# A change to a kernel

A Trainium2 kernel in raw Bass. Each change is traced through the code before it is run; then its result is given, and at the end why.

## The inputs

From the reference program:

~~~python
kernel_name = 'mk_xattn_ffn_d4_seqx_r4_22c72f'
~~~

The reference program's inputs, by name, type and shape:

~~~text
x: float32 [8, 256, 256]
ctx_768: float32 [8, 256, 192]
mask_BxS2_bf1: bool [8, 256]
L0_xattn_Wq: float32 [256, 256]
L0_xattn_Wk: float32 [192, 256]
L0_xattn_Wv: float32 [192, 256]
L0_xattn_Wo: float32 [256, 256]
L0_ffn_Wr: float32 [256, 8]
L0_ffn_W1: float32 [8, 256, 1024]
L0_ffn_W2: float32 [8, 1024, 256]
L1_xattn_Wv: float32 [128, 256]
L1_xattn_bv: float32 [128]
L1_xattn_Wt: float32 [128, 192]
L1_xattn_bt: float32 [128]
L1_ffn_wqkv: float32 [2, 256, 1536]
L1_ffn_q_scale: float32 [2, 64]
L1_ffn_k_scale: float32 [2, 64]
L1_ffn_wo: float32 [2, 512, 256]
L1_ffn_ln_g: float32 [2, 256]
L1_ffn_ln_b: float32 [2, 256]
L1_ffn_w1: float32 [2, 256, 1364]
L1_ffn_b1: float32 [2, 1364]
L1_ffn_w2: float32 [2, 682, 256]
L1_ffn_b2: float32 [2, 256]
L2_xattn_Wq: float32 [256, 256]
L2_xattn_bq: float32 [256]
L2_xattn_Wk: float32 [192, 256]
L2_xattn_bk: float32 [256]
L2_xattn_Wv: float32 [192, 256]
L2_xattn_bv: float32 [256]
L2_xattn_Wo: float32 [256, 256]
L2_xattn_bo: float32 [256]
L2_xattn_scale: float32 [1]
L2_ffn_Wg: float32 [256, 8]
L2_ffn_W1: float32 [8, 256, 1024]
L2_ffn_b1: float32 [8, 1024]
L2_ffn_W2: float32 [8, 1024, 256]
L2_ffn_b2: float32 [8, 256]
L2_ffn_Ws1: float32 [256, 1024]
L2_ffn_bs1: float32 [1024]
L2_ffn_Ws2: float32 [1024, 256]
L2_ffn_bs2: float32 [256]
L3_xattn_Wq: float32 [256, 256]
L3_xattn_Wk: float32 [192, 256]
L3_xattn_Wv: float32 [192, 256]
L3_xattn_Wo: float32 [256, 256]
L3_xattn_bo: float32 [256]
L3_ffn_router_weight: float32 [16, 256]
L3_ffn_router_bias: float32 [16]
L3_ffn_w_gate: float32 [16, 128, 256]
L3_ffn_w_up: float32 [16, 128, 256]
L3_ffn_w_down: float32 [16, 256, 128]
~~~

## The kernel

This version passes the check below. Parts that the changes do not touch are left out, as marked.

~~~python
from contextlib import ExitStack
import numpy as np
import concourse.bass as bass
from concourse import mybir
F32 = mybir.dt.float32
BF16 = mybir.dt.bfloat16
F32R = mybir.dt.float32r
U8, U32, I32 = mybir.dt.uint8, mybir.dt.uint32, mybir.dt.int32
ALU = mybir.AluOpType
ACT = mybir.ActivationFunctionType
AX_X = mybir.AxisListType.X
ds = bass.ds
P = 128
B, S, D = 8, 256, 256
T = B * S
NT = T // P
KD = D // P
DC = 192
KC = [P, DC - P]
GROUP = 512
NG = T // GROUP
TPG = GROUP // P
EPS = 1e-5
HUGE = 1e30
HEADS, HD, SLOT = 16, 16, 32
E, FF = 8, 1024
FC = FF // P
# ... lines 28 to 31 left out
DEPTH, LH, LD, WIN = 2, 8, 64, 128
INNER = LH * LD
HID = int(D * 4 * 2 / 3)
HC_FF = -(-HID // P)
HPAD = HC_FF * P
# ... lines 37 to 50 left out
    def __init__(self, sem, base):
        self.sem, self.base = sem, base
    def __call__(self, n):
        return self.sem, self.base + n
    def spent(self, n):
        self.base += n
class Steps:
    def __init__(self, count, i=0, per=0):
        self.count, self.at, self.n = count, i * per, 0
# ... lines 60 to 69 left out
        self.nc, self.ctx, self.dram, self.counts, self.tensors = nc, ctx, dram, {}, 0
# ... lines 71 to 74 left out
        self.xT = self.sb("xn_T", [P, KD, T])
# ... lines 76 to 80 left out
        self.ones = self.sb("ones", [P, P])
        self.half = self.sb("pow_half", [P, 2, P])
        self.zero = self.sb("zero", [P, 1, D])
        self.ps = ctx.enter_context(nc.psum_tensor("ps", [P, 8, 512], F32))
    def sb(self, name, shape, dt=F32, ctx=None):
        self.tensors += 1
        return (ctx or self.ctx).enter_context(self.nc.sbuf_tensor(f"{name}_{self.tensors}", shape, dt))
    def sig(self, name):
        return self.counts[name]
# ... lines 90 to 93 left out
        def _(dve):
            for name in SIGNALS:
                if name != "set_up":
                    dve.sem_inc(c.sig(name).sem, START)
        @block.sync
        def _(sp):
            for name, dst in (("x", c.x), ("ctxT", c.ctxT), ("ident", c.eye)):
                sp.dma_start(dst[:], c.dram[name]).then_inc(loaded.sem, 16)
            sp.wait_ge(*set_up(4))
            rows = c.dram["rows_in"][0:SLOT_ROWS].rearrange("(a p) d -> p a d", p=P)
            sp.dma_start(rows, c.zero[:].to_broadcast([P, SLOT_ROWS // P, D])).then_inc(c.sig("scratch_zeroed").sem, 16)
            sp.wait_ge(*loaded(48))
        @block.gpsimd
        def _(pool):
            nc.gpsimd.memset(c.ones[:], 1.0).then_inc(set_up.sem, 1)
            nc.gpsimd.memset(c.half[:, 0], 0.5).then_inc(set_up.sem, 1)
            nc.gpsimd.memset(c.half[:, 1], -0.5).then_inc(set_up.sem, 1)
            nc.gpsimd.memset(c.zero[:], 0.0).then_inc(set_up.sem, 1)
            pool.sem_inc(set_up.sem, START)
            pool.wait_ge(*set_up(4))
# ... lines 114 to 119 left out
        def _(sp):
            sp.dma_start(c.dram["out"], c.x[:]).then_inc(stored.sem, 16)
            sp.wait_ge(*stored(16))
# ... lines 123 to 129 left out
    def __init__(self, c, sb, shape):
        self.nc = c.nc
        self.sum, self.diff, self.square, self.scaled, self.mean, self.total = (
            sb("mo_" + n, shape) for n in ("sum", "diff", "square", "scaled", "mean", "total"))
# ... lines 134 to 143 left out
    nc, ctx = c.nc, ExitStack()
    stepped, variance, powered = c.sig("dve_step"), c.sig("variance"), c.sig("powered")
    normed, turned, put = c.sig("normed"), c.sig("turned"), c.sig("xT_put")
    RING = 4
    count = [0]
    with ctx:
        def sb(name, shape):
            return c.sb("ln_" + name, shape, ctx=ctx)
        rstd, var = sb("rstd", [P, NT]), sb("var", [P, NT])
        moments = Moments(c, sb, [P, NT])
        block = ctx.enter_context(nc.Block(no_gpsimd_drain=True))
# ... lines 155 to 170 left out
        def _(pool):
            for n, (lo, hi) in enumerate(NORM_GROUPS):
                pool.wait_ge(*variance(n + 1))
                nc.gpsimd.tensor_tensor(rstd[:, lo:hi], var[:, lo:hi], c.half[:, 1, lo:hi], ALU.pow
                                        ).then_inc(powered.sem, 1)
            pool.wait_ge(*powered(len(NORM_GROUPS)))
        if fetch:
            @block.sync
            def _(sp):
                fetch(sp)
        if transposed:
            @block.tensor
            def _(pe):
                for t in range(NT):
                    if t >= RING:
                        pe.wait_ge(*put(t - RING + 1))
                    pe.wait_ge(*normed(t + 1))
                    for k in range(KD):
                        ins = nc.tensor.transpose(c.ps[:, t % RING, k * P:(k + 1) * P], c.xn[:, t, k * P:(k + 1) * P],
                                                  c.ident[:])
                    ins.then_inc(turned.sem, 1)
            @block.scalar
            def _(act):
                for t in range(NT):
                    act.wait_ge(*turned(t + 1))
                    nc.scalar.copy(c.xT[:, :, t * P:(t + 1) * P],
                                   c.ps[:, t % RING, 0:D].rearrange("p (k t) -> p k t", k=KD)).then_inc(put.sem, 1)
    stepped.spent(count[0])
    for sgn, n in ((variance, len(NORM_GROUPS)), (powered, len(NORM_GROUPS)), (normed, NT)):
# ... lines 200 to 203 left out
def shifted_norm_phase(c, z, zstats, w_in, affine, fetch):
    nc, ctx = c.nc, ExitStack()
# ... lines 206 to 209 left out
    normed, turned, put = c.sig("normed"), c.sig("turned"), c.sig("xT_put")
    RING, H = 4, D // 2
# ... lines 212 to 214 left out
        def sb(name, shape):
            return c.sb("sn_" + name, shape, ctx=ctx)
        half, var = sb("half", [P, 2, NT, 2]), sb("var", [P, NT])
        mr, up, first = sb("mr", [P, 2, NT]), sb("up", [P, 2, NT]), sb("first", [1, B])
        zn = sb("zn", [P, NT, D])
        by_half, by_row = Moments(c, lambda n, s: sb("h" + n, s), [P, NT, 2]), Moments(c, sb, [P, NT])
        block = ctx.enter_context(nc.Block(no_gpsimd_drain=True))
# ... lines 222 to 251 left out
        def _(pool):
            for n, (lo, hi) in enumerate(NORM_GROUPS):
                pool.wait_ge(*variance(n + 1))
                nc.gpsimd.tensor_tensor(mr[:, 1, lo:hi], var[:, lo:hi], c.half[:, 1, lo:hi], ALU.pow
                                        ).then_inc(powered.sem, 1)
            pool.wait_ge(*powered(len(NORM_GROUPS)))
        @block.sync
        def _(sp):
            fetch(sp)
# ... lines 261 to 302 left out
    for sgn, n in ((halves, 1), (shifted, 1), (variance, len(NORM_GROUPS)), (powered, len(NORM_GROUPS)),
                   (raised, len(NORM_GROUPS)), (raised_put, len(NORM_GROUPS)), (normed, NT), (turned, NT), (put, NT),
                   (first_set, 1), (first_made, 1)):
        sgn.spent(n)
def xattn_phase(c, tag, masked=False, scale=0.25, biased=False, scale_in=False):
    nc, ctx, dram = c.nc, ExitStack(), c.dram
# ... lines 309 to 312 left out
    (loaded, mstep, k_proj, k_put, k_rest, q_proj, q_put, q_rest, stepped, variance, powered, normed, turned, x_put, v_proj, v_put, scored, max_put, max_turned, topped, scored_T, exped, weighed, o_put, o_turned, inverted, o_normed, on_turned, on_put, y_done, y_added, bias_added) = (
        c.sig(n) for n in names)
# ... lines 315 to 319 left out
    PAIRS, HALF, CH, HPCH, SLOTS = HEADS // 2, HEADS // 2, 4, 4, 8
# ... lines 321 to 325 left out
    MAX_AT = ROWS_M
    ROWS_S = ROWS_M + 1
    K_LOADS = 6 + 2 * masked
    with ctx:
        def sb(name, shape, dt=F32):
            return c.sb("xa_" + name, shape, dt, ctx)
# ... lines 332 to 352 left out
        block = ctx.enter_context(nc.Block(no_gpsimd_drain=True))
# ... lines 354 to 438 left out
        def _(pe):
# ... lines 440 to 466 left out
            def project_values(b):
# ... lines 468 to 471 left out
                for kt in range(2):
                    at = b * S + kt * P
# ... lines 474 to 611 left out
        def _(act):
# ... lines 613 to 646 left out
            def top_queries(b, half):
                act.wait_ge(*max_sent[half](16 * b + 16))
                for j in range(2):
                    at = 64 * j + MAX_AT
# ... lines 651 to 668 left out
            for j in range(2):
                at = 64 * j + MAX_AT
# ... lines 671 to 724 left out
        def _(dve):
            bank = c.ps[:, W_BANK].rearrange("p (c t) -> p c t", c=KD)
            chain = Steps(stepped)
            def find_moments(n):
# ... lines 729 to 733 left out
                st, at = c.stats[:, lo:hi], (slice(None), slice(lo, hi))
# ... lines 735 to 782 left out
            def maximum(b, h):
                half, col = h // HALF, 4 * (h % 2) + h % HALF // 2
# ... lines 785 to 800 left out
            def add(b):
                dve.wait_ge(*y_done(b + 1))
# ... lines 803 to 851 left out
    for sgn in (variance, powered):
# ... lines 853 to 856 left out
    for sgn in (k_sent, q_sent):
# ... lines 858 to 860 left out
    for par in range(2):
# ... lines 862 to 864 left out
    for sgn, n in ((k_proj, 1), (k_put, 1), (k_rest, 1), (q_proj, 1), (q_put, 1), (q_rest, 1),
                   (normed, 1), (turned, 1), (x_put, 1), (v_proj, 1), (v_put, 1), (scored, HEADS),
                   (max_put, HEADS), (max_turned, 2), (topped, 2), (scored_T, HEADS), (exped, HEADS), (weighed, CH),
                   (o_put, CH), (o_turned, 2), (inverted, 2), (o_normed, 2), (on_turned, 1), (on_put, 1), (y_done, 1),
                   (y_added, 1)):
# ... lines 870 to 889 left out
        ins = nc.tensor.transpose(c.ps[:, lg_bank, t * n:(t + 1) * n], lgT[0:n, t * P:(t + 1) * P],
                                  c.ident[0:n, 0:n])
    ins.then_inc(made.sem, 1)
def softmax_router(c, tag, top, weights, slots, rows_back, firsts, passed=None, shared=None):
    nc, ctx = c.nc, ExitStack()
    loaded, made, copied, step_s = c.sig("weights_in"), c.sig("logits"), c.sig("logitsT_put"), c.sig("dve_step")
    shifted, exped, chosen, counted = c.sig("shifted"), c.sig("exped"), c.sig("chosen"), c.sig("counted")
    with ctx:
        def sb(name, shape):
            return c.sb("ro_" + name, shape, F32, ctx)
        wr, lgT, tri = sb("wr", [P, KD, E]), sb("lgT", [P, T]), sb("tri", [P, E, E])
        upto, edges, own_row = sb("upto", [P, P]), sb("edges", [P, NT - 1]), sb("own_row", [P, NT])
        v, pr, hot = sb("v", [P, NT, E]), sb("pr", [P, NT, E]), sb("hot", [P, 2, NT, E])
        gt, eq, rank = sb("gt", [P, NT, E, E]), sb("eq", [P, NT, E, E]), sb("rank", [P, NT, E])
        m, s = sb("m", [P, NT]), sb("s", [P, NT])
        before, run = sb("before", [P, 2, NT, E]), sb("run", [P, NT, E])
        kept, spare, place = sb("kept", [P, NT]), sb("spare", [P, NT]), sb("place", [P, 2, NT])
        total, over = sb("total", [P, E]), sb("over", [P, E, NT - 1])
        n_tiles, first, less = sb("n_tiles", [P, E]), sb("first", [P, E]), sb("less", [P, E, E])
        count = [0]
        def fetch(sp):
            sp.dma_start(wr[:], c.dram[tag + "wr"]).then_inc(loaded.sem, 16)
            sp.dma_start(upto[:], c.dram["upto"]).then_inc(loaded.sem, 16)
            sp.dma_start(own_row[:], c.dram["own_row"]).then_inc(loaded.sem, 16)
            for dst, name in ((tri, "tri8"), (edges, "tile_edges")):
                sp.dma_start(dst[:], c.dram[name].partition_broadcast(P)).then_inc(loaded.sem, 16)
            if shared:
                shared.fetch(sp)
        norm_phase(c, fetch=fetch)
        block = ctx.enter_context(nc.Block(no_gpsimd_drain=True))
        @block.tensor
# ... lines 921 to 937 stand in the diff
            act.wait_ge(*shifted(1))
            nc.scalar.activation(pr[:].rearrange("p t e -> p (t e)"), v[:].rearrange("p t e -> p (t e)"),
# ... lines 940 to 945 stand in the diff
            per_token = [P, NT, E]
            dve.wait_ge(*made(NG + 1))
            dve.wait_ge(*loaded(80))
            lg = c.ps[:, 6, 0:NT * E].rearrange("p (t e) -> p t e", e=E)
# ... lines 950 to 960 left out
            ins.then_inc(chosen.sem, 1)
            dve.wait_ge(*counted(1))
# ... lines 963 to 1011 left out
            if shared:
                shared.add(dve, 0)
            count[0] = step.n
    step_s.spent(count[0])
    loaded.spent(80)
    made.spent(NG + 1)
    copied.spent(NG)
    for sgn in (shifted, exped, chosen, counted):
# ... lines 1020 to 1026 stand in the diff
    assert parts % 2 == 0
# ... lines 1028 to 1034 stand in the diff
            pool.wait_ge(*zeroed(16))
            for t in range(NT):
# ... lines 1037 to 1047 stand in the diff
            with sp.Fori(0, parts // 2) as i:
                for s in range(2):
# ... lines 1050 to 1063 stand in the diff
                    pe.wait_ge(*put(2 * i + s - 1))
                    for a in range(PART):
                        for k in range(KD):
                            ins = nc.tensor.transpose(c.ps[:, 6 * s + a // 2, (a % 2 * KD + k) * P:(a % 2 * KD + k + 1) * P],
                                                      xg[:, s, a, k * P:(k + 1) * P], c.ident[:])
                    ins.then_inc(turned.sem, 1)
        @block.scalar
# ... lines 1071 to 1076 stand in the diff
                    act.wait_ge(*turned(2 * i + s + 1))
                    nc.scalar.copy(xgT[:, ds((2 * i + s) * PART, PART)].rearrange("p a k t -> p (a k t)"),
                                   c.ps[:, 6 * s:6 * s + 2].rearrange("p b n -> p (b n)")).then_inc(put.sem, 1)
        @block.vector
# ... lines 1081 to 1086 stand in the diff
                    xt = c.x[:, ds(t, 1)].squeeze(1)
                    nc.vector.scalar_tensor_tensor(xt, c.xn[:, ds(t, 1)].squeeze(1), passed[:, ds(t, 1)], xt, ALU.mult,
                                                   ALU.add).then_inc(passing.sem, 1)
    sent.spent(16 * top * NT)
    turned.spent(parts)
    put.spent(parts)
    for par in range(2):
        in_par[par].spent(16 * (parts // 2))
    if shared:
        shared.spent()
# ... lines 1097 to 1138 stand in the diff
            dve.wait_ge(*self.y_done(TPG * g + tt + 1))
# ... lines 1140 to 1151 stand in the diff
    nc, ctx, first = c.nc, ExitStack(), tag == "L0f_"
    top = 1 if first else 2
    tiles = tile_count(top)
    loads = 2 if first else 4
    QUART = NT // 4
    w_in, h_done, h_put = [c.sig("even_expert_in"), c.sig("odd_expert_in")], c.sig("h_done"), c.sig("h_put")
    y_done, y_put, summed = c.sig("y_done"), c.sig("y_put"), c.sig("y_added")
    out_stored, back = c.sig("tile_stored"), [c.sig(f"quarter{q}_back") for q in range(4)]
    with ctx:
        weights = c.sb("weights", [P, top, NT], ctx=ctx)
        slots, rows_back = (c.sb(n, [P, top, NT], U32, ctx) for n in ("slots", "rows_back"))
        firsts = c.sb("firsts", [1, E + 1], I32, ctx)
# ... lines 1164 to 1184 stand in the diff
            return xgT[:, ds(n, 1)].squeeze(1)
        def experts(eng, body, after=None, pairs=(0, E // 2)):
            with eng.Fori(*pairs) as i:
                for par in range(2):
# ... lines 1189 to 1195 left out
        def for_spare_tiles(eng, signals):
            used = eng.value_load(firsts[0:1, E:E + 1], min_val=0, max_val=tiles)
            with eng.Fori(used, tiles):
                for sgn, n in signals:
                    eng.wait_ge(*sgn(used * n))
                    eng.sem_inc(sgn.sem, n)
        @block.sync
        def _(sp):
            def store(n, par, pair, spare=False):
                if not spare:
                    sp.wait_ge(*y_put(n + 1))
# ... lines 1207 to 1211 left out
            experts(sp, store, None, (E // 2 - 1, E // 2))
            with sp.Fori(sp.value_load(firsts[0:1, E:E + 1], min_val=0, max_val=tiles), tiles) as n:
                store(n, 0, 0, spare=True)
        @block.tensor
        def _(pe):
# ... lines 1217 to 1251 stand in the diff
                if first:
                    nc.vector.tensor_copy(y, c.ps[:, 4, 0:D]).then_inc(y_put.sem, 1)
# ... lines 1254 to 1260 stand in the diff
                xt = c.x[:, t]
                for n in range(top):
                    got = xgT[:, t].rearrange("p k t -> p (k t)") if n else c.xn[:, t]
                    if n:
                        dve.wait_ge(*summed(top * t + n))
                    nc.vector.scalar_tensor_tensor(xt, got, weights[:, n, t:t + 1], xt, ALU.mult, ALU.add
                                                   ).then_inc(summed.sem, 1)
                dve.wait_ge(*summed(top * t + top))
# ... lines 1269 to 1274 stand in the diff
                    got = xgT[:, t].rearrange("p k t -> p (k t)") if n else c.xn[:, t]
                    nc.gpsimd.indirect_dma_start(got, None, c.dram["rows_out"][0:tiles * P],
                                                 bass.IndirectOffsetOnAxis(rows_back[:, n, t:t + 1], 0)
                                                 ).then_inc(back[t // QUART].sem, 16)
            for q in range(4):
                pool.wait_ge(*back[q](16 * top * QUART))
    for par in range(2):
# ... lines 1282 to 1289 stand in the diff
    summed.spent(top * NT)
def grouped_router(c, cw, x_lead, x_less, first):
    nc, ctx = c.nc, ExitStack()
    loaded, made, copied, step_s = c.sig("weights_in"), c.sig("logits"), c.sig("logitsT_put"), c.sig("dve_step")
    scored, lead_put, rest_put = c.sig("exped"), c.sig("x_lead_put"), c.sig("x_rest_put")
    n, per = E3, E3 // NGRP3
    with ctx:
        def sb(name, shape):
            return c.sb("gr_" + name, shape, F32, ctx)
        wr, lgT = sb("wr", [P, KD, n]), sb("lgT", [P, T])
        tri4, tri16, bias = sb("tri4", [P, per, per]), sb("tri16", [P, n, n]), sb("bias", [P, 1, n])
        score, choice, hot = sb("score", [P, NT, n]), sb("choice", [P, NT, n]), sb("hot", [P, NT, n])
        gt, eq, rank = sb("gt", [P, NT, n, n]), sb("eq", [P, NT, n, n]), sb("rank", [P, NT, n])
        gs, grank, s = sb("gs", [P, NT, NGRP3]), sb("grank", [P, NT, NGRP3]), sb("s", [P, NT])
        block = ctx.enter_context(nc.Block(no_gpsimd_drain=True))
        count = [0]
        @block.sync
        def _(sp):
            sp.dma_start(wr[:], c.dram["L3f_wr"]).then_inc(loaded.sem, 16)
            sp.dma_start(tri4[:], c.dram["tri4"].partition_broadcast(P)).then_inc(loaded.sem, 16)
            sp.dma_start(tri16[:], c.dram["tri16"].partition_broadcast(P)).then_inc(loaded.sem, 16)
            sp.dma_start(bias[:], c.dram["L3f_bias"].partition_broadcast(P)).then_inc(loaded.sem, 16)
            first["sync"](sp)
        @block.tensor
        def _(pe):
            pe.wait_ge(*loaded(64))
            logits_on_pe(c, pe, wr, lgT, n, made, copied)
            pe.wait_ge(*rest_put(NG))
            first["tensor"](pe)
        @block.scalar
        def _(act):
            for g in range(NG):
                act.wait_ge(*made(g + 1))
                nc.scalar.copy(lgT[0:n, g * GROUP:(g + 1) * GROUP], c.ps[0:n, g % 2, :]).then_inc(copied.sem, 1)
# ... lines 1324 to 1326 left out
            for g in range(NG):
                nc.scalar.copy(x_lead[:, :, g * GROUP:(g + 1) * GROUP], c.xT[:, :, g * GROUP:(g + 1) * GROUP]
                               ).then_inc(lead_put.sem, 1)
            first["scalar"](act)
        @block.gpsimd
        def _(pool):
            for g in range(NG):
                cols = slice(g * GROUP, (g + 1) * GROUP)
                pool.wait_ge(*lead_put(g + 1))
                nc.gpsimd.tensor_tensor(x_less[:, :, cols], c.xT[:, :, cols],
                                        x_lead[:, :, cols].bitcast(F32), ALU.subtract).then_inc(rest_put.sem, 1)
            pool.wait_ge(*rest_put(NG))
            first["gpsimd"](pool)
# ... lines 1340 to 1386 left out
def grouped_experts(c):
    nc, ctx = c.nc, ExitStack()
    w_in = [c.sig("even_expert_in"), c.sig("odd_expert_in")]
    w_lead, w_rest, h_done, gated = c.sig("w_lead_put"), c.sig("w_rest_put"), c.sig("h_done"), c.sig("gated")
    h_put, h_lead, h_rest = c.sig("h_put"), c.sig("h_lead_put"), c.sig("h_rest_put")
    y_done, y_added = c.sig("y_done"), c.sig("y_added")
    UP = KD * I3
    WE = 2 * UP + D
    with ctx:
        cw = c.sb("cw", [P, NT, E3], ctx=ctx)
        xh, xl = (c.sb("ge_" + n, [P, KD, T], F32R, ctx) for n in ("xh", "xl"))
        w = c.sb("ge_w", [P, 2, WE], ctx=ctx)
        wh, wl = (c.sb("ge_" + n, [P, 2, WE], F32R, ctx) for n in ("wh", "wl"))
        def load_two(sp):
            for e in range(2):
                sp.dma_start(w[:, e], c.dram["L3f_w"][e]).then_inc(w_in[e].sem, 16)
        def rise(pe, e, par, g):
            n = e * NG + g
            pe.wait_ge(*h_put(n - 1))
            pe.wait_ge(*w_rest(e + 1))
            cols = slice(g * GROUP, (g + 1) * GROUP)
            for m in range(2):
                for a, (wp, xp) in enumerate(((wh, xh), (wh, xl), (wl, xh))):
                    for k in range(KD):
                        at = m * UP + k * I3
                        ins = nc.tensor.matmul(c.ps[:, 2 * (g % 2) + m, :], wp[:, par, at:at + I3], xp[:, k, cols],
                                               start=(a == 0 and k == 0), stop=(a == 2 and k == KD - 1))
            ins.then_inc(h_done.sem, 1)
        def lead(act, e, par, pair):
# ... lines 1416 to 1419 left out
        def rest(pool, e, par):
            pool.wait_ge(*w_lead(e + 1))
            nc.gpsimd.tensor_tensor(wl[:, par], w[:, par], wh[:, par].bitcast(F32), ALU.subtract
                                    ).then_inc(w_rest.sem, 1)
            if isinstance(e, int) and e == 0:
                pool.wait_ge(*w_rest(1))
# ... lines 1426 to 1429 left out
        hh, hl = (c.sb("ge_" + n, [P, 2, GROUP], F32R, ctx) for n in ("hh", "hl"))
        block = ctx.enter_context(nc.Block(no_gpsimd_drain=True))
# ... lines 1432 to 1443 left out
        def _(sp):
            with sp.Fori(0, E3 // 2 - 1) as i:
                for par in range(2):
                    e = 2 * i + par
                    sp.wait_ge(*w_rest(e + 1))
                    sp.dma_start(w[:, par], c.dram["L3f_w"][ds(e + 2, 1)].squeeze(0)).then_inc(w_in[par].sem, 16)
# ... lines 1450 to 1482 left out
        def _(pool):
            def expert(e, par, more):
                for g in range(NG):
                    pool.wait_ge(*h_lead(e * NG + g + 1))
                    nc.gpsimd.tensor_tensor(hl[:, g % 2], h[:, g % 2], hh[:, g % 2].bitcast(F32), ALU.subtract
                                            ).then_inc(h_rest.sem, 1)
                    if g == 1 and more:
                        rest(pool, e + 1, 1 - par)
            experts(pool, expert)
            pool.wait_ge(*h_rest(NG * E3))
# ... lines 1493 to 1512 left out
    for sgn in w_in:
        sgn.spent(16 * E3 // 2)
    for sgn in (w_lead, w_rest):
        sgn.spent(E3)
    for sgn in (h_done, gated, h_put, h_lead, h_rest):
# ... lines 1518 to 1520 left out
def similarity_phase(c):
    nc, ctx = c.nc, ExitStack()
# ... lines 1523 to 1525 left out
    with ctx:
        def sb(name, shape):
            return c.sb("si_" + name, shape, F32, ctx)
# ... lines 1529 to 1532 left out
        block = ctx.enter_context(nc.Block(no_gpsimd_drain=True))
        H = B // 2
        @block.sync
        def _(sp):
            sp.dma_start(w[:], c.dram["L1x_w"]).then_inc(loaded.sem, 16)
            sp.dma_start(b[:], c.dram["L1x_b"]).then_inc(loaded.sem, 16)
# ... lines 1539 to 1569 left out
        def _(act):
            act.wait_ge(*loaded(32))
            with act.Fori(0, H) as i:
                for s in range(2):
                    act.wait_ge(*projected(2 * i + s + 1))
                    for side in range(2):
                        part = c.ps[:, s, side * S:(side + 1) * S]
                        nc.scalar.activation(vt[:, s, side], part, ACT.Identity, bias=b[:, side:side + 1])
                        ins = nc.scalar.activation(sq[:, s, side * S:(side + 1) * S], part, ACT.Square,
                                                   bias=b[:, side:side + 1])
# ... lines 1580 to 1600 left out
    for sgn in (projected, squared, summed, rooted, dotted, added):
        sgn.spent(B)
def local_projections(c, d, z, qT, kT, v, t1, t2, wqkv, w_in, fetch):
    nc, ctx, dram = c.nc, ExitStack(), c.dram
# ... lines 1605 to 1609 left out
    HALF = LD // 2
    with ctx:
        def sb(name, shape):
            return c.sb("lp_" + name, shape, F32, ctx)
# ... lines 1614 to 1618 left out
        block = ctx.enter_context(nc.Block(no_gpsimd_drain=True))
        SETUP = 6
        @block.sync
        def _(sp):
            sp.dma_start(gain[:], dram["L1f_gain"][d].partition_broadcast(P)).then_inc(loaded.sem, 16)
            sp.dma_start(rope[:], dram["rope"]).then_inc(loaded.sem, 16)
            fetch(sp)
# ... lines 1626 to 1776 left out
    for sgn, n in ((z_staged, 1), (h_turned, 1), (h_put, 1), (qkv_done, 2), (squared, 2), (v_put, 2), (summed, 2),
                   (rooted, 2), (lengthed, 2), (q_rot, 2), (k_rot, 2), (qk_turned, 4), (qk_put, 4)):
        sgn.spent(B * n)
def local_weighing(c, d, z, zstats, qT, kT, v, wo, mask, w, w_in):
    nc, ctx, dram = c.nc, ExitStack(), c.dram
# ... lines 1782 to 1784 left out
     weighed, o_put, y_done, added) = (c.sig(n) for n in names)
# ... lines 1786 to 1788 left out
        def sb(name, shape, dt=F32):
            return c.sb("lw_" + name, shape, dt, ctx)
# ... lines 1791 to 1796 left out
        block = ctx.enter_context(nc.Block(no_gpsimd_drain=True))
# ... lines 1798 to 1804 left out
        def _(sp):
            sp.dma_start(w[:], dram["L1f_w1"][d]).then_inc(w_in.sem, 16)
# ... lines 1807 to 1967 left out
    for sgn, n in ((q_staged, HC), (v_staged, 1), (scored, LH), (topped, LH), (negated, LH), (exped, LH),
                   (inverted, LH), (p_normed, LH), (p_turned, LH), (p_put, LH), (weighed, LH // 2), (o_put, 2),
                   (y_done, 1), (added, 2)):
# ... lines 1971 to 1984 left out
    nc, ctx, dram = c.nc, ExitStack(), c.dram
    loaded, affine_in, joined = c.sig("weights_in"), c.sig("affine_in"), c.sig("x_joined")
    h_done, gated, h_put = c.sig("h_done"), c.sig("gated"), c.sig("h_put")
    y_done, added = c.sig("y_done"), c.sig("y_added")
    with ctx:
        def sb(name, shape):
            return c.sb("lf_" + name, shape, F32, ctx)
        w2 = sb("w2", [P, HC_FF, D])
        b1, b2, affine = sb("b1", [P, 2, HC_FF]), sb("b2", [1, D]), sb("affine", [P, 2, KD])
# ... lines 1994 to 2001 left out
        (xh, xl), (w1h, w1l), (w2h, w2l), (hh, hl) = (
            [c.sb(f"lf_{n}_{part}", shape, F32R, ctx) for part in ("lead", "less")] for n, shape in (
                ("x", [P, KD, T]), ("w1", [P, KD, 2 * HPAD]), ("w2", [P, NH, D]), ("h", [P, NH + 1, GROUP])))
        x_lead, x_rest, w_lead, w_rest, h_lead, h_rest = (c.sig(n) for n in (
            "x_lead_put", "x_rest_put", "w_lead_put", "w_rest_put", "h_lead_put", "h_rest_put"))
        block = ctx.enter_context(nc.Block(no_gpsimd_drain=True))
# ... lines 2008 to 2052 left out
            def lead_x(g):
                cols = slice(g * GROUP, (g + 1) * GROUP)
                nc.scalar.copy(xh[:, :, cols], c.xT[:, :, cols]).then_inc(x_lead.sem, 1)
# ... lines 2056 to 2126 left out
            def _(sp):
                sp.wait_ge(*w_rest(NH))
                sp.dma_start(w1[:], dram["L1f_wqkv"][d + 1]).then_inc(c.sig("local_weights_in").sem, 16)
    w1_in.spent(16)
    loaded.spent(48)
    for sgn in (x_lead, x_rest):
        sgn.spent(NG)
    for sgn in (w_lead, w_rest):
        sgn.spent(NH + 1)
    for sgn in (h_done, gated, h_put, h_lead, h_rest):
# ... lines 2137 to 2145 left out
        w_in, zstats = c.sig("local_weights_in"), c.sb("lo_stats", [P, NT, 2, 2, 3], ctx=ctx)
# ... lines 2147 to 2159 left out
    for tag, w1, w2 in (("L0f_", a["L0_ffn_W1"], a["L0_ffn_W2"]),
                        ("L2f_", a["L2_ffn_W1"], a["L2_ffn_W2"])):
# ... lines 2162 to 2245 left out
def kernel(**inputs):
# ... lines 2247 to 2251 left out
    for name, a in _layouts(inputs).items():
        arrays[f"in_{name}_dram"] = a
        dram[name] = nc.dram_tensor(f"in_{name}_dram", a.shape, _mybir.dt.from_np(a.dtype), kind="ExternalInput").ap()
    out = nc.dram_tensor("out_0_dram", (B, S, D), _mybir.dt.float32, kind="ExternalOutput").ap()
    dram["out"] = out.rearrange("b (t p) d -> p (b t) d", p=P)
    for name, rows in (("rows_in", SLOT_ROWS + T), ("rows_out", SLOT_ROWS)):
        dram[name] = nc.dram_tensor(name, (rows, D), _mybir.dt.float32, kind="Internal").ap()
    for name in ("x_keys", "x_queries"):
        dram[name] = nc.dram_tensor(name, (B, 2 * D, S), _mybir.dt.float32, kind="Internal").ap()
# ... lines 2261 to 2264 left out
~~~

## The check

Each version is built for the chip and then run in the instruction-level simulator with its race detector on. The run must end, and the outputs must be finite and agree with the reference within bounds. A version can fail by a data race, a semaphore race, a deadlock, NaN or inf, wrong values, a read of memory that it has not written, or a refusal by the build. The simulator fills memory that was never written with NaN and refuses most reads of bytes that still belong to an earlier tile.

## Change 1, to the kernel above

~~~diff
--- before.py
+++ after.py
@@ -921,17 +921,20 @@
         def _(pe):
             pe.wait_ge(*loaded(80))
             logits_on_pe(c, pe, wr, lgT, E, made, copied, lg_bank=6)
+            def count_choices():
+                pe.wait_ge(*chosen(1))
+                flat = hot[:, top - 1].rearrange("p t e -> p (t e)")
+                nc.tensor.matmul(c.ps[:, 7, 0:NT * E], upto[:], flat, start=True, stop=True)
+                nc.tensor.matmul(c.ps[:, 7, NT * E:2 * NT * E], c.ones[:], flat, start=True, stop=True
+                                 ).then_inc(counted.sem, 1)
             if shared:
-                shared.rise(pe, 0)
-            pe.wait_ge(*chosen(1))
-            flat = hot[:, top - 1].rearrange("p t e -> p (t e)")
-            nc.tensor.matmul(c.ps[:, 7, 0:NT * E], upto[:], flat, start=True, stop=True)
-            nc.tensor.matmul(c.ps[:, 7, NT * E:2 * NT * E], c.ones[:], flat, start=True, stop=True
-                             ).then_inc(counted.sem, 1)
-            if shared:
-                shared.fall(pe, 0)
+                shared.products(pe, 0, count_choices)
+            else:
+                count_choices()
         @block.scalar
         def _(act):
+            if shared:
+                shared.lead_x(act, 0)
             for g in range(NG):
                 act.wait_ge(*made(g + 1))
                 nc.scalar.copy(lgT[0:E, g * GROUP:(g + 1) * GROUP], c.ps[0:E, g % 2, :]).then_inc(copied.sem, 1)
@@ -940,6 +943,13 @@
                                  ACT.Exp).then_inc(exped.sem, 1)
             if shared:
                 shared.activate(act, 0)
+        if shared:
+            @block.gpsimd
+            def _(pool):
+                shared.rest_x(pool, nc.gpsimd, 0)
+                shared.split_weights(pool)
+                shared.rest(pool, nc.gpsimd, 0)
+                pool.wait_ge(*shared.h_rest(FC))
         @block.vector
         def _(dve):
             step = Steps(step_s)
@@ -1020,7 +1030,7 @@
         sgn.spent(1)
 def tile_count(top):
     return top * T // P + E - 1
-def dispatch_phase(c, tag, top, slots, passed, xgT, load, shared=None):
+def dispatch_phase(c, tag, top, slots, passed, xgT, xg, load, load_w2, split_first, shared=None):
     nc, ctx = c.nc, ExitStack()
     PART = 4
     parts = -(-tile_count(top) // PART)
@@ -1028,7 +1038,6 @@
     sent, zeroed, in_par = c.sig("rows_sent"), c.sig("scratch_zeroed"), [c.sig("even_part_in"), c.sig("odd_part_in")]
     turned, put, passing = c.sig("turned"), c.sig("xT_put"), c.sig("dve_step")
     with ctx:
-        xg = c.sb("di_rows", [P, 2, PART, D], ctx=ctx)
         block = ctx.enter_context(nc.Block(no_gpsimd_drain=True))
         @block.gpsimd
         def _(pool):
@@ -1037,11 +1046,17 @@
                 for n in range(top):
                     nc.gpsimd.indirect_dma_start(c.dram["rows_in"], bass.IndirectOffsetOnAxis(slots[:, n, t:t + 1], 0),
                                                  c.xn[:, t], None).then_inc(sent.sem, 16)
+            if shared:
+                shared.finish(pool)
+            split_first(pool)
             pool.wait_ge(*sent(16 * top * NT))
         @block.sync
         def _(sp):
-            load(sp, 1, 1)
-            if not shared:
+            if shared:
+                load(sp, 0, 0)
+                load(sp, 1, 1, with_w2=False)
+            else:
+                load(sp, 1, 1)
                 load(sp, 0, 0)
             sp.wait_ge(*sent(16 * top * NT))
             rows = c.dram["rows_in"][0:parts * PART * P].rearrange("(a p) d -> p a d", p=P)
@@ -1050,14 +1065,13 @@
                     sp.wait_ge(*turned(2 * i + s - 1))
                     sp.dma_start(xg[:, s], rows[:, ds((2 * i + s) * PART, PART)]).then_inc(in_par[s].sem, 16)
             if shared:
-                shared.finish(sp)
-                load(sp, 0, 0)
+                sp.wait_ge(*turned(parts))
+                load_w2(sp, 1, 1)
         @block.tensor
         def _(pe):
             if shared:
                 with pe.Fori(1, NG) as g:
-                    shared.rise(pe, g)
-                    shared.fall(pe, g)
+                    shared.products(pe, g)
             with pe.Fori(0, parts // 2) as i:
                 for s in range(2):
                     pe.wait_ge(*in_par[s](16 * i + 16))
@@ -1071,6 +1085,7 @@
         def _(act):
             if shared:
                 with act.Fori(1, NG) as g:
+                    shared.lead_x(act, g)
                     shared.activate(act, g)
             with act.Fori(0, parts // 2) as i:
                 for s in range(2):
@@ -1081,6 +1096,8 @@
         def _(dve):
             if shared:
                 with dve.Fori(1, NG) as g:
+                    shared.rest_x(dve, nc.vector, g)
+                    shared.rest(dve, nc.vector, g)
                     shared.add(dve, g)
             else:
                 with dve.Fori(0, NT) as t:
@@ -1097,42 +1114,84 @@
     else:
         passing.spent(NT)
 class SharedExpert:
-    def __init__(self, c, ctx, w1, w2, b1):
-        self.c, self.w1, self.w2, self.b1 = c, w1, w2, b1
+    RING, LAG = 4, 2
+    def __init__(self, c, ctx, w1, w2, leads, rests):
+        self.c, self.w1, self.w2, (self.lead1, self.lead2), (self.rest1, self.rest2) = c, w1, w2, leads, rests
+        self.b1 = c.sb("sh_b1", [P, FC], ctx=ctx)
         self.b2 = c.sb("sh_b2", [1, D], ctx=ctx)
-        self.h = c.sb("sh_h", [P, FC, GROUP], ctx=ctx)
-        self.w_in = c.sig("shared_in")
+        self.h = c.sb("sh_h", [P, 2, GROUP], ctx=ctx)
+        self.hh, self.hl = (c.sb("sh_" + n, [P, self.RING, GROUP], F32R, ctx) for n in ("hh", "hl"))
+        self.xh, self.xl = (c.sb("sh_" + n, [P, KD, GROUP], F32R, ctx) for n in ("xh", "xl"))
+        self.w_in, self.w_rest = c.sig("shared_in"), c.sig("w_rest_put")
+        self.x_lead, self.x_rest = c.sig("x_lead_put"), c.sig("x_rest_put")
         self.h_done, self.h_put, self.y_done, self.y_added = (c.sig(n) for n in ("h_done", "h_put", "y_done",
                                                                                 "y_added"))
+        self.h_lead, self.h_rest = c.sig("h_lead_put"), c.sig("h_rest_put")
     def fetch(self, sp):
-        for dst, name in ((self.w1, "w1s"), (self.w2, "w2s"), (self.b1, "b1s"), (self.b2[:], "b2s")):
+        for dst, name in ((self.w1, "w1s"), (self.w2, "w2s"), (self.b1[:], "b1s"),
+                          (self.b2[:], "b2s")):
             sp.dma_start(dst, self.c.dram["L2f_" + name]).then_inc(self.w_in.sem, 16)
-    def rise(self, pe, g):
+    def split_weights(self, pool):
+        nc, lead_put = self.c.nc, self.c.sig("w_lead_put")
+        pool.wait_ge(*self.w_in(64))
+        for n, (w, lead, rest) in enumerate(((self.w1, self.lead1, self.rest1), (self.w2, self.lead2, self.rest2))):
+            nc.gpsimd.tensor_copy(lead, w).then_inc(lead_put.sem, 1)
+            pool.wait_ge(*lead_put(n + 1))
+            nc.gpsimd.tensor_tensor(rest, w, lead.bitcast(F32), ALU.subtract).then_inc(self.w_rest.sem, 1)
+    def lead_x(self, act, g):
+        act.wait_ge(*self.h_done(FC * g))
+        self.c.nc.scalar.copy(self.xh[:], self.c.xT[:, :, ds(g * GROUP, GROUP)]).then_inc(self.x_lead.sem, 1)
+    def rest_x(self, eng, nc_eng, g):
+        eng.wait_ge(*self.x_lead(g + 1))
+        nc_eng.tensor_tensor(self.xl[:], self.c.xT[:, :, ds(g * GROUP, GROUP)], self.xh[:].bitcast(F32), ALU.subtract
+                             ).then_inc(self.x_rest.sem, 1)
+    def rise(self, pe, g, f):
         nc, c = self.c.nc, self.c
-        pe.wait_ge(*self.w_in(64))
-        for f in range(FC):
-            pe.wait_ge(*self.h_put(FC * g + max(f - 1, 0)))
+        pe.wait_ge(*self.h_put(FC * g + max(f - 1, 0)))
+        for n, (w, x) in enumerate(((self.lead1, self.xh), (self.lead1, self.xl), (self.rest1, self.xh))):
             for k in range(KD):
-                ins = nc.tensor.matmul(c.ps[:, f % 2, :], self.w1[:, k, f * P:(f + 1) * P],
-                                       c.xT[:, k, ds(g * GROUP, GROUP)], start=(k == 0), stop=(k == KD - 1))
-            ins.then_inc(self.h_done.sem, 1)
-    def fall(self, pe, g):
+                ins = nc.tensor.matmul(c.ps[:, f % 2, :], w[:, k, f * P:(f + 1) * P], x[:, k],
+                                       start=(n == 0 and k == 0), stop=(n == 2 and k == KD - 1))
+        ins.then_inc(self.h_done.sem, 1)
+    def fall(self, pe, g, f):
         nc, c = self.c.nc, self.c
-        pe.wait_ge(*self.h_put(FC * g + FC))
+        pe.wait_ge(*self.h_lead(FC * g + f + 1))
+        pe.wait_ge(*self.h_rest(FC * g + f + 1))
+        for tt in range(TPG):
+            for n, (h, w) in enumerate(((self.hh, self.lead2), (self.hh, self.rest2), (self.hl, self.lead2))):
+                ins = nc.tensor.matmul(c.ps[:, 2 + tt, 0:D], h[:, f % self.RING, tt * P:(tt + 1) * P], w[:, f],
+                                       start=False, stop=(f == FC - 1 and n == 2))
+            if f == FC - 1:
+                ins.then_inc(self.y_done.sem, 1)
+    def products(self, pe, g, between=None):
+        nc, c = self.c.nc, self.c
+        pe.wait_ge(*self.w_rest(2))
+        pe.wait_ge(*self.x_rest(g + 1))
         pe.wait_ge(*self.y_added(TPG * g))
         for tt in range(TPG):
-            out = c.ps[:, 2 + tt, 0:D]
-            nc.tensor.matmul(out, c.ones[0:1, :], self.b2[:], start=True, stop=False)
-            for f in range(FC):
-                ins = nc.tensor.matmul(out, self.h[:, f, tt * P:(tt + 1) * P], self.w2[:, f], start=False,
-                                       stop=(f == FC - 1))
-            ins.then_inc(self.y_done.sem, 1)
+            nc.tensor.matmul(c.ps[:, 2 + tt, 0:D], c.ones[0:1, :], self.b2[:], start=True, stop=False)
+        for f in range(FC + self.LAG):
+            if f < FC:
+                self.rise(pe, g, f)
+            if f == FC // 2 and between:
+                between()
+            if f >= self.LAG:
+                self.fall(pe, g, f - self.LAG)
     def activate(self, act, g):
+        nc = self.c.nc
         act.wait_ge(*self.w_in(64))
         for f in range(FC):
             act.wait_ge(*self.h_done(FC * g + f + 1))
-            self.c.nc.scalar.activation(self.h[:, f], self.c.ps[:, f % 2, :], ACT.Silu, bias=self.b1[:, f:f + 1]
-                                        ).then_inc(self.h_put.sem, 1)
+            act.wait_ge(*self.h_rest(FC * g + f - 1))
+            nc.scalar.activation(self.h[:, f % 2], self.c.ps[:, f % 2, :], ACT.Silu, bias=self.b1[:, f:f + 1]
+                                 ).then_inc(self.h_put.sem, 1)
+            act.wait_ge(*self.h_put(FC * g + f + 1))
+            nc.scalar.copy(self.hh[:, f % self.RING], self.h[:, f % 2]).then_inc(self.h_lead.sem, 1)
+    def rest(self, eng, nc_eng, g):
+        for f in range(FC):
+            eng.wait_ge(*self.h_lead(FC * g + f + 1))
+            nc_eng.tensor_tensor(self.hl[:, f % self.RING], self.h[:, f % 2],
+                                 self.hh[:, f % self.RING].bitcast(F32), ALU.subtract).then_inc(self.h_rest.sem, 1)
     def add(self, dve, g):
         c = self.c
         for tt in range(TPG):
@@ -1140,12 +1199,16 @@
             xt = c.x[:, ds(g * TPG + tt, 1)].squeeze(1)
             c.nc.vector.scalar_tensor_tensor(xt, c.ps[:, 2 + tt, 0:D], 0.1, xt, ALU.mult, ALU.add
                                              ).then_inc(self.y_added.sem, 1)
-    def finish(self, sp):
-        sp.wait_ge(*self.y_done(TPG * NG))
+    def finish(self, eng):
+        eng.wait_ge(*self.y_done(TPG * NG))
     def spent(self):
         self.w_in.spent(64)
-        self.h_done.spent(FC * NG)
-        self.h_put.spent(FC * NG)
+        self.c.sig("w_lead_put").spent(2)
+        self.w_rest.spent(2)
+        for sgn in (self.x_lead, self.x_rest):
+            sgn.spent(NG)
+        for sgn in (self.h_done, self.h_put, self.h_lead, self.h_rest):
+            sgn.spent(FC * NG)
         self.y_done.spent(TPG * NG)
         self.y_added.spent(TPG * NG)
 def expert_phases(c, tag):
@@ -1164,21 +1227,46 @@
         passed = c.sb("passed", [P, NT], ctx=ctx) if first else None
         w1 = c.sb("ex_w1", [P, 2, KD, FF], ctx=ctx)
         w2 = c.sb("ex_w2", [P, 2, FC, D], ctx=ctx)
+        w2_lead, w2_rest = (c.sb("ex_w2_" + n, [P, 2, FC, D], F32R, ctx) for n in ("lead", "rest"))
         b1 = c.sb("ex_b1", [P, 2, FC], ctx=ctx)
         b2 = c.sb("ex_b2", [P, 2, D], ctx=ctx)
-        shared = None if first else SharedExpert(c, ctx, w1[:, 0], w2[:, 0], b1[:, 0])
+        shared = None if first else SharedExpert(
+            c, ctx, w1[:, 0], w2[:, 0],
+            *((m[:, 1].rearrange("p f d -> p (f d)").rearrange("p (k f) -> p k f", k=KD), m[:, 0])
+              for m in (w2_lead, w2_rest)))
         softmax_router(c, tag, top, weights, slots, rows_back, firsts, passed, shared)
         xgT = c.sb("ex_tiles", [P, tiles + 1, KD, P], ctx=ctx)
-        def load(sp, e, par):
-            parts = [(w1[:, par], "w1"), (w2[:, par], "w2")]
-            parts += [] if first else [(b1[:, par], "b1")]
+        def load_w2(sp, e, par):
+            sp.dma_start(w2[:, par], c.dram[tag + "w2"][ds(e, 1)].squeeze(0)).then_inc(w_in[par].sem, 16)
+        def load(sp, e, par, with_w2=True):
+            parts = [(w1[:, par], "w1")] + ([] if first else [(b1[:, par], "b1")])
             for dst, name in parts:
                 sp.dma_start(dst, c.dram[tag + name][ds(e, 1)].squeeze(0)).then_inc(w_in[par].sem, 16)
+            if with_w2:
+                load_w2(sp, e, par)
             if not first:
                 sp.dma_start(b2[:, par], c.dram[tag + "b2"][ds(e, 1)].squeeze(0).partition_broadcast(P)
                              ).then_inc(w_in[par].sem, 16)
-        dispatch_phase(c, tag, top, slots, passed, xgT, load, shared)
-        h = c.sb("ex_h", [P, FC, P], ctx=ctx)
+        w_lead, w_rest, h_lead, h_rest = (c.sig(n) for n in ("w_lead_put", "w_rest_put", "h_lead_put", "h_rest_put"))
+        CHUNKS = 2
+        PC = FC // CHUNKS
+        def split(pool, e):
+            par = e % 2
+            pool.wait_ge(*w_in[par](16 * loads * (e // 2 + 1)))
+            nc.gpsimd.tensor_copy(w2_lead[:, par], w2[:, par]).then_inc(w_lead.sem, 1)
+            pool.wait_ge(*w_lead(e + 1))
+            nc.gpsimd.tensor_tensor(w2_rest[:, par], w2[:, par], w2_lead[:, par].bitcast(F32), ALU.subtract
+                                    ).then_inc(w_rest.sem, 1)
+        xg = c.sb("di_rows", [P, 2, 4, D], ctx=ctx) if first else w2[:, 1].rearrange("p (s a) d -> p s a d", s=2)
+        dispatch_phase(c, tag, top, slots, passed, xgT, xg, load, load_w2, lambda pool: split(pool, 0), shared)
+        if first:
+            h, hh, hl = (None, *(c.sb("ex_" + n, [P, FC, P], F32R, ctx)[:] for n in ("hh", "hl")))
+        else:
+            h, hh, hl = (m[:, 0:2].rearrange("p a n -> p (a n)").rearrange("p (f t) -> p f t", f=FC)
+                         for m in (shared.h, shared.hh, shared.hl))
+        DONE = CHUNKS if first else FC
+        def risen(f):
+            return c.ps[:, f // PC, f % PC * P:(f % PC + 1) * P] if first else c.ps[:, f % 4, 0:P]
         block = ctx.enter_context(nc.Block(no_gpsimd_drain=True))
         out_rows = c.dram["rows_out"].rearrange("(a p) d -> p a d", p=P)
         def tile_of(n):
@@ -1217,35 +1305,60 @@
             def ffn(n, par, pair):
                 pe.wait_ge(*w_in[par](pair * 16 * loads + 16 * loads))
                 for f in range(FC):
-                    if f >= 4:
+                    if f >= 4 and not first:
                         pe.wait_ge(*h_put(FC * n + f - 3))
                     for k in range(KD):
-                        ins = nc.tensor.matmul(c.ps[:, f % 4, 0:P], w1[:, par, k, f * P:(f + 1) * P],
+                        ins = nc.tensor.matmul(risen(f), w1[:, par, k, f * P:(f + 1) * P],
                                                tile_of(n)[:, k], start=(k == 0), stop=(k == KD - 1))
-                    ins.then_inc(h_done.sem, 1)
+                    if not first or f % PC == PC - 1:
+                        ins.then_inc(h_done.sem, 1)
                 pe.wait_ge(*y_put(n))
-                for f in range(FC):
-                    pe.wait_ge(*h_put(FC * n + f + 1))
-                    ins = nc.tensor.matmul(c.ps[:, 4, 0:D], h[:, f], w2[:, par, f], start=(f == 0),
-                                           stop=(f == FC - 1))
+                pe.wait_ge(*w_rest(2 * pair + par + 1))
+                for half in range(CHUNKS):
+                    pe.wait_ge(*h_lead(CHUNKS * n + half + 1))
+                    for a, (hp, wp) in enumerate(((hh, w2_lead), (hh, w2_rest), (hl, w2_lead))):
+                        if a == 2:
+                            pe.wait_ge(*h_rest(CHUNKS * n + half + 1))
+                        for f in range(half * PC, half * PC + PC):
+                            ins = nc.tensor.matmul(c.ps[:, 4, 0:D], hp[:, f], wp[:, par, f], start=(a == 0 and f == 0),
+                                                   stop=(a == 2 and f == FC - 1))
                 ins.then_inc(y_done.sem, 1)
             experts(pe, ffn)
-            for_spare_tiles(pe, [(h_done, FC), (y_done, 1)])
+            for_spare_tiles(pe, [(h_done, DONE), (y_done, 1)])
         @block.scalar
         def _(act):
             def activate(n, par, pair):
+                if first:
+                    for half in range(CHUNKS):
+                        act.wait_ge(*h_done(CHUNKS * n + half + 1))
+                        nc.scalar.activation(hh[:, half * PC:(half + 1) * PC].rearrange("p f t -> p (f t)"),
+                                             c.ps[:, half, :], ACT.Relu).then_inc(h_lead.sem, 1)
+                    return
                 for f in range(FC):
-                    if not first and f == 0:
+                    if f == 0:
                         act.wait_ge(*w_in[par](pair * 16 * loads + 16 * loads))
                     act.wait_ge(*h_done(FC * n + f + 1))
-                    nc.scalar.activation(h[:, f], c.ps[:, f % 4, 0:P], ACT.Relu if first else ACT.Silu,
-                                         bias=0.0 if first else b1[:, par, f:f + 1]).then_inc(h_put.sem, 1)
+                    nc.scalar.activation(h[:, f], c.ps[:, f % 4, 0:P], ACT.Silu, bias=b1[:, par, f:f + 1]
+                                         ).then_inc(h_put.sem, 1)
+                    if f % PC == PC - 1:
+                        act.wait_ge(*h_put(FC * n + f + 1))
+                        nc.scalar.copy(hh[:, f + 1 - PC:f + 1], h[:, f + 1 - PC:f + 1]).then_inc(h_lead.sem, 1)
             experts(act, activate)
-            for_spare_tiles(act, [(h_put, FC)])
+            for_spare_tiles(act, [(h_lead, CHUNKS)] if first else [(h_put, FC), (h_lead, CHUNKS)])
         @block.vector
         def _(dve):
             def put_out(n, par, pair):
                 y = tile_of(n).rearrange("p k t -> p (k t)")
+                for half in range(CHUNKS):
+                    at = slice(half * PC, (half + 1) * PC)
+                    dve.wait_ge(*h_lead(CHUNKS * n + half + 1))
+                    if first:
+                        ins = nc.vector.scalar_tensor_tensor(
+                            hl[:, at].rearrange("p f t -> p (f t)"), c.ps[:, half, :], 0.0,
+                            hh[:, at].rearrange("p f t -> p (f t)").bitcast(F32), ALU.max, ALU.subtract)
+                    else:
+                        ins = nc.vector.tensor_tensor(hl[:, at], h[:, at], hh[:, at].bitcast(F32), ALU.subtract)
+                    ins.then_inc(h_rest.sem, 1)
                 if not first:
                     dve.wait_ge(*w_in[par](pair * 16 * loads + 16 * loads))
                 dve.wait_ge(*y_done(n + 1))
@@ -1254,7 +1367,7 @@
                 else:
                     nc.vector.tensor_tensor(y, c.ps[:, 4, 0:D], b2[:, par], ALU.add).then_inc(y_put.sem, 1)
             experts(dve, put_out)
-            for_spare_tiles(dve, [(y_put, 1)])
+            for_spare_tiles(dve, [(h_rest, CHUNKS), (y_put, 1)])
             for t in range(NT):
                 if t % QUART == 0:
                     dve.wait_ge(*back[t // QUART](16 * top * QUART))
@@ -1269,6 +1382,8 @@
                 tile_stats(c, t)
         @block.gpsimd
         def _(pool):
+            for e in range(1, E):
+                split(pool, e)
             pool.wait_ge(*out_stored(16 * tiles))
             for t in range(NT):
                 for n in range(top):
@@ -1282,8 +1397,13 @@
         w_in[par].spent(16 * loads * (E // 2))
         back[par].spent(16 * top * QUART)
         back[par + 2].spent(16 * top * QUART)
-    h_done.spent(FC * tiles)
-    h_put.spent(FC * tiles)
+    h_done.spent(DONE * tiles)
+    if not first:
+        h_put.spent(FC * tiles)
+    for sgn in (h_lead, h_rest):
+        sgn.spent(CHUNKS * tiles)
+    for sgn in (w_lead, w_rest):
+        sgn.spent(E)
     y_done.spent(tiles)
     y_put.spent(tiles)
     out_stored.spent(16 * tiles)
~~~

### Trace

1. Hunks in order.
- Router PE: `count_choices` (bank 7) moves into `shared.products`. ACT gains `lead_x`. A Pool block gains `rest_x`, `split_weights`, `rest`.
- Dispatch: takes `xg`, `load_w2`, `split_first`. Pool gains `finish` and the split of expert 0. SP loads expert 0 early and w2 of expert 1 late. PE, ACT and DVE get the new shared calls.
- `SharedExpert`: float32r pairs `xh/xl`, `hh/hl` (ring of 4), `lead/rest` weights, and the signals `w_lead_put`, `w_rest_put`, `x_lead_put`, `x_rest_put`, `h_lead_put`, `h_rest_put`; `spent` is extended.
- `expert_phases`: `w2_lead`, `w2_rest`, `split`, aliases of `h/hh/hl`, and `xg` on `w2[:, 1]`.
- Expert block: three-product second matmul into bank 4, chunks of 4, Pool splits for experts 1 to 7, and new spent counts.

2. Shapes. `m[:, 1]` is [P, 8, 256], 2048 elements, viewed as [P, 2, 1024] for `lead1`/`rest1`. `w2[:, 1]` viewed with s=2 is [P, 2, 4, 256], which equals the old `di_rows`. `shared.h` is 2×512, viewed as 8×128, and so are the first two ring slots of `hh` and `hl`. All sizes agree.

3. Space for L2f. The expert tensors are w1, w2 and the pair (65536 bytes), xgT 40×1024 (40960), shared h/hh/hl/xh/xl (28672), and about 3.5 KB of small ones: roughly 135.5 KiB. The persistent tensors lie partly in omitted lines 71 to 80, so the total cannot be formed. Nothing printed shows an overflow.

4. Shared rise and activate, g=0. f=0 waits `h_put(0)` and writes bank 0; f=1 also waits `h_put(0)` and writes bank 1; f=2 waits `h_put(1)`, so bank 0 has been read. At f=7 it waits `h_put(6)`, so f=5 has left bank 1. For g=1, f=0 waits `h_put(8)`. ACT at f waits `h_rest(f-1)`, which covers the reader of `h[:, f % 2]` from f-2. The copy into `hh` waits `h_put(f+1)`. Banks 0 and 1 are safe.

5. Can ring slot f%4 be rewritten while PE reads it? Slot 0 is rewritten at f=4, after `h_done(5)`. PE had issued fall(1) before rise(4), hence fall(0) too. The Trainium skill's TensorE page says matmuls complete in program order. `hl` slot 0 follows `h_lead(5)`, hence the same order. At the last trips f=8 and 9 only falls 6 and 7 run, and each of the four tt raises `y_done` once.

6. Does `between` deadlock? At f=4 PE waits `chosen(1)`, which needs DVE and `exped`. ACT issues Exp before `activate`, and PE's earlier waits need only ACT and Pool. Pool in turn waits for `w_in(64)` and ACT. No cycle forms. Bank 7 is apart from 0 to 6, and open groups in banks 2 to 5 keep their bits.

7. `xh` and `xl` at g=1: ACT waits `h_done(8)`, so all rises of g=0 have read both. DVE waits `x_lead(2)`; PE waits `x_rest(2)`. `b2` is covered because `w_rest(2)` follows Pool's `w_in(64)`. In each trip DVE does all eight `rest` subtractions before `add`, and PE needs no add within the trip.

8. Dispatch loads. `load(sp, 0, 0)` overwrites `w1[:, 0]` and `w2[:, 0]`. Their only shared readers are the two Pool splits of the router block, and PE there waited `w_rest(2)`. The shared b1 now has its own tensor. `load_w2(sp, 1, 1)` waits `turned(parts)`, all 10 parts, so no transpose still reads `xg`. Four increments of 16 reach 64 on each parity.

9. Dispatch Pool: `shared.finish(pool)` waits `y_done(16)`, so PE has finished with `lead2 = w2_lead[:, 0]`. Then `split(pool, 0)` waits `w_in[0](64)`, issues `nc.gpsimd.tensor_copy(w2_lead[:, 0], ...)`, then `pool.wait_ge(*w_lead(e + 1))`, then reads `w2_lead[:, 0]` in the subtraction. Which value does that wait name?

10. `w_lead` is `c.sig("w_lead_put")`, and `sig` returns the one object in `counts`; its call gives `base + n`. In the router block `split_weights` raised that same semaphore twice. The router's closing lines spend `step_s`, `loaded`, `made`, `copied`, `shifted`, `exped`, `chosen` and `counted`, not this one. The 2 is spent only in `SharedExpert.spent`, which `dispatch_phase` calls after its `with ctx:` has ended. The Pool body is therefore built with the old base b. The semaphore stands at b+2 when the wait asks for b+1. It passes at once, whether or not the copy has finished; the wait that would cover the copy is b+3.

11. Does another wait order copy and subtraction? They are neighbours on Pool, and only this wait stands between them. The subtraction reads all 2048 elements per partition that the copy is writing. The Trainium skill's GPSIMD page says completion gates whatever waits on the semaphore and does not hold back the next Pool instruction; it names stale reads for partitions of another core. Here each core reads its own partitions, so silicon may well give right values. The model's rule for same-core Pool pairs is not stated. The kernel otherwise guards such pairs, as in `pool.wait_ge(*lead_put(n + 1))`. On every schedule the pair has no semaphore order.

12. Correction of scope: L0f has no shared expert, so its `w_lead(1)` is b+1 from b and is right. For L2f experts 1 to 7 the base has moved by 2: e=1 waits b+4, exactly after its own copy. `w_rest(1)` on PE in the expert block is b+3, also right. Only expert 0 of L2f is bare.

13. Expert block, first: PE at n waits `h_lead` and `h_rest` for both halves, so banks 0 and 1 are free before n+1 writes them. DVE reads a bank only after ACT raised `h_lead`. `hh` is rewritten after `h_done(2n+1)`, which follows the second matmuls of n-1. `hl` is rewritten after DVE's own `y_done(n)`. For not first, f=4 waits `h_put(8n+1)`, which frees bank 0.

14. Spare tiles: ACT, DVE and PE top up h_lead 2, h_rest 2, h_done 2 or 8, h_put 8 for L2f, y 1 each, matching the spent counts. SP's weight refill stands in omitted lines 1207 to 1211 and is not judged. The float32r operands are written by ACT, DVE or Pool and read by PE; subtractions read `bitcast(F32)`.

15. Weighing. Banks, rings, loads and counts close. One fault remains: the stale base makes the wait in L2f's `split(pool, 0)` empty, leaving a read of `w2_lead[:, 0]` unordered with its write. It occurs on every schedule, and values would probably still be right. The forecast is a data race on that tensor, with doubt only over whether two neighbouring Pool instructions are held to it.

Verdict before the run: it fails with a data race (chance of passing: 17 in 100).

### Result

The version failed with a data race.

~~~text
RaceCondition: Single-core race (core 0)
READ(ex_w2_lead_258) without proper synchronization with prior op WRITE(ex_w2_lead_258) which is Pool instruction #484, but this READ is only synchronized with Pool instructions through #451.
Prior Instruction I-14096 :  PL TensorCopy wait:S[even_expert_in]>=192 out=[dt.float32r@ex_w2_lead_258_set:[[4096, 128], [1, 2048]]] in=[dt.float32@ex_w2_257_set:[[4096, 128], [1, 2048]]]  update:S[w_lead_put]++1
Current Instruction I-14098 :  PL TensorTensor wait:S[w_lead_put]>=31 out=[dt.float32r@ex_w2_rest_259_set:[[4096, 128], [1, 2048]]] in=[dt.float32@ex_w2_257_set:[[4096, 128], [1, 2048]], dt.float32@ex_w2_lead_258_set:[[4096, 128], [1, 2048]]] op=AluOpType.subtract  update:S[w_rest_put]++1
~~~

## Trying a fix

Steps 9 to 12 found this. The race on `w2_lead` is that pair: I-14098 waits for 31, base 30 plus one, while `split_weights` had already brought `w_lead_put` to 32. It needs 33, so its two increments must be spent between the router and dispatch.

~~~diff
--- before.py
+++ after.py
@@ -1204,5 +1204,4 @@
     def spent(self):
         self.w_in.spent(64)
-        self.c.sig("w_lead_put").spent(2)
         self.w_rest.spent(2)
         for sgn in (self.x_lead, self.x_rest):
@@ -1236,4 +1235,6 @@
               for m in (w2_lead, w2_rest)))
         softmax_router(c, tag, top, weights, slots, rows_back, firsts, passed, shared)
+        if shared:
+            c.sig("w_lead_put").spent(2)
         xgT = c.sb("ex_tiles", [P, tiles + 1, KD, P], ctx=ctx)
         def load_w2(sp, e, par):
~~~

With the base moved to 32 before dispatch is built, `split(pool, 0)` waits for 33, which only its own copy supplies. The later experts keep their values, since the 2 is still spent once, and no shared code in dispatch waits on `w_lead_put`. `w_rest_put` must stay as it is, for `products` still waits for `w_rest(2)` there. No space is added. The remaining risk is a fault in the L2f expert block that the race hid, or in its left-out refill lines. Chance of passing: 83 in 100.

The patched version passed the check.

The run confirms that moving the spend closes the race and that nothing else fails the check; the patched version was not run on a chip. The patch cures the fault: the subtraction now waits for its own copy. In the first try, "must be spent between the router and dispatch" is too strong: `split` could also have asked for `w_lead(3)` for L2f's expert 0. No other printed place shows the slip.

## Why change 1 failed

The rule that decides the case, that neighbouring Pool instructions need proper synchronization between a write and a read of the same bytes, comes from the message. Before the change nothing protected this pair, because it did not exist: PE read `w2` itself. The Trainium skill's "GPSIMD Engine Reference" has a core start the next instruction after finishing its own share; both operands cover 128 partitions, so each core reads what it wrote. Likely only the checker objects.

The trace in hindsight. The forecast of a data race was right, and steps 9, 10 and 12 decided it. Step 11 left open whether two neighbouring Pool instructions on the same partitions are held to a semaphore; the result settles that the checker holds them to it, and settles nothing about silicon. Step 6 left out that ACT reaches `activate` only after DVE's `shifted(1)`, yet that needs no later PE work, so its close stands. Steps 3 and 14 noted left-out lines and rested no finding on them.

To carry over. When a phase starts to raise a semaphore that a later block also counts from, check that the later block counts from the right value: either the spent call stands before that block is built, and waits inside it which meant the old counts are dropped or moved, or the base stays and each new wait adds the increments already made.
